# A change to a kernel

A Trainium2 kernel in raw Bass. Each change is traced through the code before it is run; then its result is given, and at the end why.

## The inputs

The reference program's inputs, by name, type and shape:

~~~text
L0_attn_x: float32 [4, 256, 256]
L0_attn_norm1_w: float32 [256]
L0_attn_left_W: float32 [256, 256]
L0_attn_left_b: float32 [256]
L0_attn_right_W: float32 [256, 256]
L0_attn_right_b: float32 [256]
L0_attn_conv_w: float32 [4, 256]
L0_attn_conv_b: float32 [256]
L0_attn_ga_W: float32 [256, 256]
L0_attn_ga_b: float32 [256]
L0_attn_gx_W: float32 [256, 256]
L0_attn_gx_b: float32 [256]
L0_attn_a_param: float32 [256]
L0_attn_out_W: float32 [256, 256]
L0_attn_out_b: float32 [256]
L0_attn_norm2_w: float32 [256]
L0_attn_up1_W: float32 [256, 768]
L0_attn_up1_b: float32 [768]
L0_attn_up2_W: float32 [256, 768]
L0_attn_up2_b: float32 [768]
L0_attn_down_W: float32 [768, 256]
L0_attn_down_b: float32 [256]
L0_ffn_gate_w: float32 [256, 8]
L0_ffn_w1: float32 [8, 256, 1024]
L0_ffn_b1: float32 [8, 1024]
L0_ffn_w2: float32 [8, 1024, 256]
L0_ffn_b2: float32 [8, 256]
L0_c: float32 [4, 256]
L0_wmod: float32 [256, 1536]
~~~

## The kernel

This version passes the check below. Parts that the changes do not touch are left out, as marked.

~~~python
from contextlib import ExitStack
import concourse.bass as bass
from concourse import mybir
ALU = mybir.AluOpType
ACT = mybir.ActivationFunctionType
F32 = mybir.dt.float32
F32R = mybir.dt.float32r
I32 = mybir.dt.int32
BF16 = mybir.dt.bfloat16
P = 128
HT = 512
CAP = 320
class Order:
    def __init__(self):
        self.filled, self.drained, self.at, self.next = [0] * 8, [0] * 8, {}, 0
    def take(self, key, drains=1, bank=None):
        b = self.next if bank is None else bank
        self.next = (b + 1) % 8
        self.filled[b] += 1
        self.at[key] = (b, self.filled[b], self.drained[b])
        self.drained[b] += drains
    def loop(self, key, bank):
        self.at[key] = (bank, self.filled[bank], self.drained[bank])
class Steps:
    def __init__(self, engine, sem):
        self.engine, self.sem, self.n = engine, sem, 0
    def mark(self, ins):
        ins.then_inc(self.sem, 1)
        self.n += 1
        return self.n
    def need(self, n):
        self.engine.wait_ge(self.sem, n)
    def link(self, ins):
        self.need(self.mark(ins))
def adaln_block(nc, I, out):
    B, S, D = I["L0_attn_x"].shape
    H = I["L0_attn_left_W"].shape[1]
    F = I["L0_attn_up1_W"].shape[1]
    _, E = I["L0_ffn_gate_w"].shape
    FE = I["L0_ffn_w1"].shape[2]
    T = B * S
    NH = T // HT
    TT = T // P
    TH = HT // P
    BH = HT // S
    KD, KH, KF, KE = D // P, H // P, F // P, FE // P
    TAPS = I["L0_attn_conv_w"].shape[0]
    PAD = TAPS - 1
    assert KD == 2 and KH == KD and KF == 6 and NH == 2 and BH == 2 and E == 8 and KE == 8
    EPACK = KD * FE
    assert KE * D == EPACK
    names = [("norm1_w", KD), ("left_b", KH), ("right_b", KH), ("conv_w", TAPS * KH), ("conv_b", KH),
             ("ga_b", KH), ("gx_b", KH), ("a_param", KH), ("out_b", KD), ("norm2_w", KD),
             ("up1_b", KF), ("up2_b", KF), ("down_b", KD)]
    row, NV = {}, 0
# ... lines 56 to 70 stand in the diff
                order.take(("gate", hf, m, g))
    def take_out(hf):
# ... lines 73 to 81 stand in the diff
    order.take(("ms2", 0))
    order.take(("rb2", 0), drains=2)
    def take_up(hf, m):
        order.take(("up1", hf, m))
        order.take(("up2", hf, m))
    def take_down(hf):
        for dt in range(KD):
            order.take(("down", hf, dt))
    def take_x2t(hf):
        for p in range(2):
            order.take(("x2t", hf, p), drains=2)
    def take_xh2(hf):
        for dt in range(KD):
            order.take(("xh2", hf, dt), drains=2)
    def take_biases(hf):
        for p in range(2):
            order.take(("b2", hf, p))
    def take_h2t(hf):
        for p in range(2):
            order.take(("h2t", hf, p))
# ... lines 102 to 109 left out
    order.take(("rb2", 1), drains=2)
# ... lines 111 to 124 left out
    order.take(("logits", 0), drains=2)
# ... lines 126 to 131 left out
    order.take(("busy", 1), drains=0)
    take_xh2(1)
    order.take(("logits", 1), drains=2)
# ... lines 135 to 138 left out
    order.take(("busy", 2), drains=0)
# ... lines 140 to 143 left out
    with ctx:
        sem = lambda n: ctx.enter_context(nc.semaphore(n))
        bank = [ctx.enter_context(nc.psum_tensor(f"bank{b}", [P, HT], F32)) for b in range(8)]
        filled = [sem(f"bank_filled{b}") for b in range(8)]
        drained = [sem(f"bank_drained{b}") for b in range(8)]
        SA, CA, GA, SB, CB, GB = range(6)
# ... lines 150 to 167 left out
        mod = new("mod", [2 * 5, B])
# ... lines 169 to 171 left out
        cT = new("cT", [KD, B])
# ... lines 173 to 180 left out
        before = new("before", [E, E])
        earlier, all_ones = new("earlier", [P], BF16), new("all_ones", [P], BF16)
# ... lines 183 to 189 left out
        lru = new("lru", [8, KH])
# ... lines 191 to 216 left out
        square = at("square", o_r1, [KD, T])
# ... lines 218 to 221 left out
        HB = HT * 4
# ... lines 223 to 229 left out
        xhat = at("xhat", o_t + 6 * HB, [TT, D])
# ... lines 231 to 274 left out
        ones = small[:, 0:1]
# ... lines 276 to 278 left out
        def M(which, dt, b):
            return mod[:, 2 * which + dt, b:b + 1]
# ... lines 281 to 285 left out
        x_in = [sem(f"x_in{h}") for h in range(NH)]
        vec_in, c_in, ffn_in = sem("vec_in"), sem("c_in"), sem("ffn_in")
        wmod_in, wmod2_in, wmod3_in, vec2_in = sem("wmod_in"), sem("wmod2_in"), sem("wmod3_in"), sem("vec2_in")
# ... lines 289 to 291 left out
        par_in, softplus_done = sem("par_in"), sem("softplus_done")
        ident_done, consts_done = sem("ident_done"), sem("consts_done")
        silu_done, sigmoid_done = sem("silu_done"), sem("sigmoid_done")
        lru_done = sem("lru_done")
        mv_done, std_done, xhat_done = sem("mv_done"), sem("std_done"), sem("xhat_done")
        square_done, rinv_done = sem("square_done"), sem("rinv_done")
# ... lines 298 to 312 left out
        a_scattered, b_scattered = [sem(f"a_scattered{h}") for h in range(NH)], [sem(f"b_scattered{h}") for h in range(NH)]
# ... lines 314 to 321 left out
        low_kept, low_joined = sem("low_kept"), sem("low_joined")
        eg_hi_done, eg_lo_done = sem("eg_hi_done"), sem("eg_lo_done")
        stored = sem("stored")
        dve_step, pool_step = sem("dve_step"), sem("pool_step")
# ... lines 326 to 332 stand in the diff
        gb_table = nc.dram_tensor("gb_table", (B, D), F32, kind="Internal").ap()
        def overflowed(engine):
            engine.wait_ge(overflow_done, 1)
            return engine.value_load(overflow[0:1, 0:1], min_val=0, max_val=1)
        def load_vectors(engine, some, done):
            for name, k in some:
                v = I["L0_attn_" + name]
                v = v.rearrange("(k p) -> k p", p=P) if name != "conv_w" else v.rearrange("t (k p) -> (t k) p", p=P)
                engine.dma_start(rows[row[name]:row[name] + k, :], v).then_inc(done, 16)
# ... lines 342 to 355 stand in the diff
            sp.dma_start(wmod[:, :, 2 * D:], packed(I["L0_wmod"])[:, :, 2 * D:GB * D]).then_inc(wmod2_in, 16)
            sp.dma_start(wmod_gb[:], packed(I["L0_wmod"])[:, :, GB * D:]).then_inc(wmod3_in, 16)
            load_a(4)
# ... lines 359 to 371 left out
            sp.dma_start(by_expert[:, 0:CAP, 0:D],
                         xr[0:CAP].rearrange("(e c) d -> e c d", e=1).to_broadcast([E, CAP, D])).then_inc(rows_filled, 16)
            sp.dma_start(out_rows[T:T + CAP], xr[0:CAP]).then_inc(spare_in, 16)
            sp.wait_ge(blank_done, 2)
            for k in range(ST):
                n = P if k < ST - 1 else LAST
                sp.dma_start(by_expert[:, k * P:k * P + n, D:DX].rearrange("e p d -> p e d"),
                             blank[0:n, k:k + 1, :].to_broadcast([n, E, EXTRA])).then_inc(blank_in, 16)
# ... lines 380 to 384 left out
            sp.dma_start(gbb[:].rearrange("p b d -> p (b d)"),
                         gb_table.rearrange("(o b) d -> o (b d)", o=1).to_broadcast([P, B * D])).then_inc(gbb_in, 16)
# ... lines 387 to 420 left out
            with sp.Else():
# ... lines 422 to 435 left out
                for hf in range(NH):
                    sp.wait_ge(acc_done, (hf + 1) * TH)
                    sp.dma_start(out_view[:, hf * TH:(hf + 1) * TH, :], acc[:, hf * TH:(hf + 1) * TH, :]).then_inc(stored, 16)
                sp.wait_ge(stored, 16 * NH)
        @block.tensor
        def _(pe):
            def begin(key):
                b, _, need = order.at[key]
                if need:
                    pe.wait_ge(drained[b], need)
                return b, bank[b]
            def end(ins, b):
                ins.then_inc(filled[b], 1)
            def until_drained(key, times=1):
                b, _, before_ = order.at[key]
                pe.wait_ge(drained[b], before_ + times)
            def transposes(key, src, n, rows_, step=P):
                b, ps = begin(key)
                for j in range(n):
                    ins = nc.tensor.transpose(ps[:, j * step:j * step + rows_], src(j), ident[0:rows_, 0:rows_])
                end(ins, b)
            def product(key, w, x, k, n=HT):
                b, ps = begin(key)
                for c in range(k):
                    for t, (l, r) in enumerate(three(w(c), x(c))):
                        ins = nc.tensor.matmul(ps[:, 0:n], l, r, start=(c == 0 and t == 0), stop=(c == k - 1 and t == 2))
                end(ins, b)
                return ins
            def mean_square(key, hf, n):
                b, ps = begin(key)
                for dt in range(KD):
                    pe.wait_ge(square_done, KD * n + dt + 1)
                    for j in range(TH):
                        ins = nc.tensor.matmul(ps[:, j:j + 1], square[:, dt, hf * HT + j * P:hf * HT + (j + 1) * P], ones,
                                               start=(dt == 0 and j == 0), stop=(dt == KD - 1 and j == TH - 1))
                end(ins, b)
            def spread(key, hf):
                b, ps = begin(key)
                for j in range(TH):
                    ins = nc.tensor.matmul(ps[:, j * P:(j + 1) * P], rinv[:, hf, j:j + 1].to_broadcast([P, P]), ident[:],
# ... lines 476 to 481 stand in the diff
            until_drained("cT")
            def modulation(key, js):
                b, ps = begin(key)
                for j in js:
                    for k in range(KD):
                        ins = nc.tensor.matmul(ps[:, j * B:(j + 1) * B], wmod[:, k, j * P:(j + 1) * P], cT[:, k, :],
                                               start=(k == 0), stop=(k == KD - 1))
                end(ins, b)
            pe.wait_ge(wmod_in, 16)
            modulation("mod_a", range(2 * KD))
            def x_blocks(key, hf, src):
                for dt in range(KD):
# ... lines 494 to 508 stand in the diff
                    ins = nc.tensor.matmul(ps[:], raw_a[:, n, c, m * P:(m + 1) * P], x[:, c, hs[hf]], start=(c == 0), stop=(c == KD - 1))
                end(ins, b)
            def wm(n, k):
# ... lines 512 to 518 left out
            def side(name, n, hf):
                until_drained(("rb", hf), 2)
                pe.wait_ge(a_in[n], 16)
                for m in range(KH):
                    whole_product((name, hf, m), n, m, xn, hf)
            def stay_busy(key, w, n):
                b, ps = begin(key)
                for k in range(n):
# ... lines 527 to 536 stand in the diff
                    pe.wait_ge(a_in[2 + g], 16)
                for m in range(KH):
                    for g in range(2):
                        whole_product(("gate", hf, m, g), 2 + g, m, u, hf)
# ... lines 541 to 543 left out
                    whole_product(("out", hf, dt), 4, dt, y_all, hf)
            def mean_square2(hf):
                mean_square(("ms2", hf), hf, hf + 2)
            def spread2(hf):
# ... lines 548 to 557 stand in the diff
                ins = nc.tensor.matmul(ps[0:B, 0:D], cT[:, k, :], wmod_gb[:, k, :], start=(k == 0), stop=(k == KD - 1))
            end(ins, b)
            pe.wait_ge(ffn_in, 16 * 3)
            transposes("b1", lambda j: rows_e[0:E * KE, :], 1, E * KE)
# ... lines 562 to 572 left out
            def down(hf, dts=range(KD)):
                wm_ready(3)
                for dt in dts:
                    w, v = wm(2, KF)(dt), split_of(v_hi, v_lo, hf)
                    b, ps = begin(("down", hf, dt))
                    for c in range(KF):
                        pe.wait_ge(v_hi_done, KF * hf + c + 1)
                        pe.wait_ge(v_lo_done, KF * hf + c + 1)
                        for t, (l, r) in enumerate(three(w(c), v(c))):
# ... lines 582 to 594 left out
            def xhat2_blocks(hf):
                pe.wait_ge(xhat_done, hf + 3)
                for dt in range(KD):
                    transposes(("xh2", hf, dt), lambda j: xhat2[:, j, dt * P:(dt + 1) * P], TH, P)
            def logits(hf):
                b, ps = begin(("logits", hf))
                for dt in range(KD):
                    until_drained(("xh2", hf, dt), 2)
# ... lines 603 to 627 left out
            def second_biases(hf):
                until_drained(("cwT", hf))
# ... lines 630 to 672 left out
            def all_experts():
                pe.wait_ge(h2_hi, NH * KD)
                pe.wait_ge(h2_lo, NH * KD)
                with pe.Fori(0, E) as e:
                    pe.wait_ge(e1_hi_done, e + 1)
                    pe.wait_ge(e1_lo_done, e + 1)
                    for n in range(NH * KE):
                        hf, f = n // KE, n % KE
                        b, _, need = order.at[("s1", n % 4)]
                        pe.wait_ge(drained[b], e * (NH * KE // 4) + need + n // 4)
# ... lines 683 to 688 left out
                    for t8 in range(TT):
                        hf = t8 // TH
                        if t8 % TH == 0:
                            pe.wait_ge(eg_hi_done, e * NH * KE + (hf + 1) * KE)
                            pe.wait_ge(eg_lo_done, e * NH * KE + (hf + 1) * KE)
                        b, _, need = order.at[("rest", t8 % 4)]
                        pe.wait_ge(drained[b], e * (TT // 4) + need + t8 // 4)
# ... lines 696 to 706 left out
            def first_layer(e):
# ... lines 708 to 712 left out
                for f in range(KE):
                    b, _, need = order.at[("s1", f % 4)]
                    pe.wait_ge(drained[b], e * (KE // 4) + need + f // 4)
# ... lines 716 to 719 left out
            def second_layer(e):
# ... lines 721 to 724 left out
                for k, n in slot_tiles:
                    b, _, need = order.at[("rest", 2 + k % 2)]
                    per = 1 if k % 2 else 2
                    pe.wait_ge(drained[b], e * per + need + k // 2)
# ... lines 729 to 740 left out
            with pe.If(ov == 0):
                for j in range(2):
                    b, _, need = order.at[("rest", j)]
                    pe.wait_ge(drained[b], need)
# ... lines 745 to 757 left out
        def _(act):
            def full(key):
                b, n, _ = order.at[key]
                act.wait_ge(filled[b], n)
                return b, bank[b]
            def until_drained(key, times=1):
                b, _, before_ = order.at[key]
                act.wait_ge(drained[b], before_ + times)
            hs = [slice(h * HT, (h + 1) * HT) for h in range(NH)]
            act.dma_start(c_row[0:B, :], I["L0_c"]).then_inc(c_in, 16)
# ... lines 768 to 773 stand in the diff
            def m_hi(n):
                act.wait_ge(m_in[n], 16)
                nc.scalar.activation(wm_hi[:, n], raw_m[:, n], ACT.Copy).then_inc(wm_hi_done, 1)
            def ln_root(n):
                hf = (n - 1) % NH
                act.wait_ge(mv_done, n)
                nc.scalar.activation(std[:, hf * TH:(hf + 1) * TH], mv[:, hf * TH:(hf + 1) * TH, 1], ACT.Sqrt,
                                     bias=eps_ln).then_inc(std_done, 1)
            def squares(hf, key, times):
                for dt in range(KD):
                    until_drained((key, hf, dt), times)
                    nc.scalar.activation(square[:, dt, hs[hf]], hT[:, dt, hs[hf]], ACT.Square).then_inc(square_done, 1)
            def mean_root(key, hf):
                b, ps = full(key)
                nc.scalar.activation(rms[:, hf, :], ps[:, 0:TH], ACT.Sqrt, bias=eps_rms, scale=1.0 / D).then_inc(drained[b], 1)
            def hi_of_n(hf, key):
# ... lines 790 to 808 stand in the diff
                n = hf * KH + m
                b, ps = full(("right", hf, m))
                nc.scalar.activation(rbuf[:, n, :, PAD:], ps[:].rearrange("p (b s) -> p b s", b=BH), ACT.Identity,
                                     bias=C("right_b", m)).then_inc(drained[b], 1)
                nc.scalar.activation(u[:, m, hs[hf]], ps[:], ACT.Identity, bias=lru[:, 7, m:m + 1],
                                     scale=C("conv_w", PAD * KH + m)).then_inc(drained[b], 1)
            def left(hf):
                for m in range(KH):
                    b, ps = full(("left", hf, m))
                    nc.scalar.activation(gel[:, m, hs[hf]], ps[:], ACT.Gelu, bias=C("left_b", m)).then_inc(drained[b], 1)
            def gate_functions(hf, m):
                for g, bias in enumerate(("ga_b", "gx_b")):
                    b, ps = full(("gate", hf, m, g))
                    nc.scalar.activation(tmp[:, 4 * g + hf * KH + m, :], ps[:], ACT.Sigmoid, bias=C(bias, m)).then_inc(drained[b], 1)
            def decays(hf):
                for k in range(hf * KH, (hf + 1) * KH):
                    m = k % KH
                    until_drained(("gate", hf, m, 0))
                    nc.scalar.activation(tmp[:, 8 + k, :], tmp[:, k, :], ACT.Exp, scale=lru[:, 5, m:m + 1]).then_inc(lru_out, 1)
                    act.wait_ge(lru_out, 2 * k + 1)
                    nc.scalar.activation(tmp[:, k, :], tmp[:, k, :], ACT.Tanh, scale=lru[:, 6, m:m + 1]).then_inc(lru_out, 1)
# ... lines 830 to 832 left out
                    nc.scalar.activation(tmp[:, k, :], tmp[:, k, :], ACT.Sqrt).then_inc(root_out, 1)
            def keep_x(hf):
                for dt in range(KD):
                    b, ps = full(("xr", hf, dt))
# ... lines 837 to 844 stand in the diff
            decays(0)
            right(1, 0)
            right(1, 1)
            roots(0)
            left(1)
# ... lines 850 to 852 left out
            squares(0, "out", 1)
# ... lines 854 to 857 left out
            def v_hi_of(n):
                until_drained(("up2", n // KF, n % KF))
                nc.scalar.activation(v_hi[:, n % KF, hs[n // KF]], v_tile[n % 4], ACT.Copy).then_inc(v_hi_done, 1)
            def up_gelu(n):
                b, ps = full(("up1", n // KF, n % KF))
                if n >= 4:
                    until_drained(("up2", (n - 4) // KF, (n - 4) % KF))
                nc.scalar.activation(g_tile[n % 4], ps[:], ACT.Gelu, bias=C("up1_b", n % KF)).then_inc(drained[b], 1)
                if n >= 1:
                    v_hi_of(n - 1)
            def keep_x2(hf):
                for p in range(2):
                    until_drained(("x2t", hf, p))
# ... lines 871 to 877 left out
            def numerators(hf):
                ts = slice(hf * TH, (hf + 1) * TH)
                until_drained(("logits", hf), 2)
# ... lines 881 to 926 left out
            def all_experts():
# ... lines 928 to 933 left out
                with act.Fori(0, E) as e:
# ... lines 935 to 938 left out
                    for n in range(NH * KE):
                        hf, f = n // KE, n % KE
                        b, base, before_ = order.at[("s1", n % 4)]
                        act.wait_ge(filled[b], e * (NH * KE // 4) + base + n // 4 + 1)
                        act.wait_ge(g_free, e * NH * KE + n + 1)
                        nc.scalar.activation(g_raw[:, n % 4, :], bank[b][:], ACT.Gelu,
                                             bias=b1_now[:, f:f + 1]).then_inc(drained[b], 1)
                        act.wait_ge(drained[b], e * (NH * KE // 4) + before_ + n // 4 + 1)
# ... lines 947 to 955 left out
            def own_gelu(e, f):
# ... lines 957 to 961 left out
                nc.scalar.activation(own_raw[:, f % 4, :], bank[b][:, 0:CAP], ACT.Gelu, bias=b1c[:, g:g + 1]).then_inc(drained[b], 1)
# ... lines 963 to 995 left out
        def _(dve):
            st = Steps(dve, dve_step)
            def full(key):
                b, n, _ = order.at[key]
                dve.wait_ge(filled[b], n)
                return b, bank[b]
            def until_drained(key, times=1):
                b, _, before_ = order.at[key]
                dve.wait_ge(drained[b], before_ + times)
            hs = [slice(h * HT, (h + 1) * HT) for h in range(NH)]
            nc.vector.memset(small[:, 0:1], 1.0).then_inc(consts_done, 1)
            nc.vector.memset(small[:, 1:2], 1e-5)
            nc.vector.memset(small[:, 2:3], 1e-8).then_inc(consts_done, 1)
            pads = st.mark(nc.vector.memset(rbuf[:, :, :, 0:PAD], 0.0))
            for e in range(E):
                slot_base_ready = st.mark(nc.vector.memset(slot_base[:, e:e + 1], float(e * T + 1)))
            dve.sem_inc(g_free, 4)
            def ln_stats(tile):
                for j, src in tile:
                    last = nc.vector.bn_stats(stat[:, j, :], src)
                st.link(last)
# ... lines 1017 to 1019 left out
            def ln_apply(tile, dst, n, empties=None, first=0):
                hf = (n - 1) % NH
                dve.wait_ge(std_done, n)
                st.link(nc.vector.reciprocal(rstd[:, hf * TH:(hf + 1) * TH], std[:, hf * TH:(hf + 1) * TH]))
                for k, (j, src) in enumerate(tile):
                    last = nc.vector.tensor_scalar(dst[:, j - first, :], src, mv[:, j, 0:1], rstd[:, j:j + 1], ALU.subtract, ALU.mult)
                    if empties and k % 2 == 1:
                        last.then_inc(drained[empties[k // 2]], 1)
                return last
            def x_tiles(hf):
                return [(j, x_tok[:, j, :]) for j in range(hf * TH, (hf + 1) * TH)]
            dve.wait_ge(sigmoid_done, 1)
            nc.vector.tensor_tensor(c_row[0:B, :], c_row[0:B, :], c_sig[0:B, :], ALU.mult).then_inc(silu_done, 1)
            dve.wait_ge(x_in[0], 16)
            ln_stats(x_tiles(0))
            b, ps = full("cT")
# ... lines 1036 to 1044 stand in the diff
                st.link(nc.vector.reciprocal(lru[:, 2, :], lru[:, 2, :]))
                st.link(nc.vector.tensor_tensor(lru[:, 2, :], lru[:, 2, :], lru[:, 1, :], ALU.mult))
                st.link(nc.vector.tensor_tensor(lru[:, 3, :], lru[:, 2, :], lru[:, 2, :], ALU.mult))
                SERIES = 9
                st.link(nc.vector.tensor_scalar(lru[:, 4, :], lru[:, 3, :], 1.0 / (2 * SERIES + 1), None, ALU.mult))
                for k in range(SERIES - 1, 0, -1):
                    st.link(nc.vector.scalar_tensor_tensor(out=lru[:, 4, :], in0=lru[:, 4, :], scalar=1.0 / (2 * k + 1), in1=lru[:, 3, :],
                                                           op0=ALU.add, op1=ALU.mult))
                st.link(nc.vector.scalar_tensor_tensor(out=lru[:, 4, :], in0=lru[:, 4, :], scalar=1.0, in1=lru[:, 2, :], op0=ALU.add, op1=ALU.mult))
                st.link(nc.vector.tensor_scalar(lru[:, 3, :], a_par, 0.0, 0.5, ALU.max, ALU.mult))
# ... lines 1055 to 1066 stand in the diff
                    for q in range(BH):
                        bb = hf * BH + q
# ... lines 1069 to 1074 stand in the diff
            nc.vector.tensor_copy(cols[:], ps[:, 0:NV]).then_inc(drained[b], 1)
            def rms_inverse(key, hf, n):
                until_drained(key)
                nc.vector.reciprocal(rinv[:, hf, :], rms[:, hf, :]).then_inc(rinv_done, 1)
            def rms_apply(key, hf, src, w):
                b, ps = full(key)
                for dt in range(KD):
                    until_drained((src[0], hf, dt), src[1])
                for dt in range(KD):
                    ins = nc.vector.scalar_tensor_tensor(out=xn[:, dt, hs[hf]], in0=hT[:, dt, hs[hf]], scalar=C(w, dt), in1=ps[:],
                                                         op0=ALU.mult, op1=ALU.mult)
                    ins.then_inc(drained[b], 1)
                until_drained(key, 2)
            def rms_lo(key, hf, n):
                b, _, _ = order.at[key]
                for dt in range(KD):
                    dve.wait_ge(n_hi_done, KD * (n - 1) + dt + 1)
# ... lines 1092 to 1101 stand in the diff
            def conv(n):
                hf, m = n // KH, n % KH
                until_drained(("right", hf, m), 2)
                for k in range(PAD):
                    ins = nc.vector.scalar_tensor_tensor(
                        out=u[:, m, hs[hf]].rearrange("p (b s) -> p b s", b=BH), in0=rbuf[:, n, :, k:k + S],
                        scalar=C("conv_w", k * KH + m), in1=u[:, m, hs[hf]].rearrange("p (b s) -> p b s", b=BH),
                        op0=ALU.mult, op1=ALU.add)
                    if k < PAD - 1:
                        st.link(ins)
# ... lines 1112 to 1119 stand in the diff
                nc.vector.tensor_tensor(wm_lo[:, n], raw_m[:, n], wm_hi[:, n].bitcast(F32), ALU.subtract).then_inc(wm_lo_done, 1)
                done_m.append(n)
            done_m = []
            m_lo(0)
            m_lo(1)
            def bounded(g, s1, s2):
                st.mark(nc.vector.tensor_scalar(s1, g, 0.0, 2.0, ALU.is_ge, ALU.mult))
                st.link(nc.vector.tensor_scalar(s2, g, -1.0, None, ALU.mult))
                st.link(nc.vector.tensor_tensor(s2, s2, g, ALU.max))
                st.link(nc.vector.tensor_scalar(s2, s2, 0.25, None, ALU.max))
                st.link(nc.vector.scalar_tensor_tensor(out=g, in0=s1, scalar=-1.0, in1=s2, op0=ALU.add, op1=ALU.mult))
            def u_of(k):
                return ui[:, k % KH, hs[k // KH]]
            def inputs(hf):
                for k in range(hf * KH, (hf + 1) * KH):
                    until_drained(("gate", hf, k % KH, 1))
                    last = st.mark(nc.vector.tensor_tensor(u_of(k), u[:, k % KH, hs[k // KH]], tmp[:, 4 + k, :], ALU.mult))
                return last
            def recur(k):
                dve.wait_ge(root_out, k + 1)
                st.link(nc.vector.scalar_tensor_tensor(out=tmp[:, k, :], in0=tmp[:, 8 + k, :], scalar=1.0, in1=tmp[:, k, :],
                                                       op0=ALU.add, op1=ALU.mult))
                st.link(nc.vector.tensor_tensor(u_of(k), u_of(k), tmp[:, k, :], ALU.mult))
                for q in range(BH):
# ... lines 1144 to 1146 left out
                until_drained(("left", k // KH, k % KH))
                nc.vector.tensor_tensor(y_all[:, k % KH, hs[k // KH]], gel[:, k % KH, hs[k // KH]], u_of(k), ALU.mult).then_inc(y_done, 1)
            def x1_of(hf):
                for dt in range(KD):
                    b, ps = full(("out", hf, dt))
                    nc.vector.scalar_tensor_tensor(out=hT[:, dt, hs[hf]], in0=ps[:], scalar=C("out_b", dt), in1=hT[:, dt, hs[hf]],
                                                   op0=ALU.add, op1=ALU.add).then_inc(drained[b], 1)
# ... lines 1154 to 1157 left out
            nc.vector.tensor_copy(mod[:, 2 * GA:2 * GB, :], ps[:, 2 * GA * B:2 * GB * B].rearrange("p (j b) -> p j b", b=B)).then_inc(drained[b], 1)
            until_drained("mod_b")
# ... lines 1160 to 1178 left out
            def v_of(n):
                hf, m = n // KF, n % KF
                until_drained(("up1", hf, m))
# ... lines 1182 to 1184 left out
                nc.vector.scalar_tensor_tensor(out=v_tile[n % 4], in0=ps[:], scalar=C("up2_b", m), in1=g_tile[n % 4],
                                               op0=ALU.add, op1=ALU.mult).then_inc(drained[b], 1)
            def x2_of(hf):
                for dt in range(KD):
                    b, ps = full(("down", hf, dt))
                    nc.vector.scalar_tensor_tensor(out=tmp[:, 2 + dt, :], in0=ps[:], scalar=C("down_b", dt), in1=hT[:, dt, hs[hf]],
                                                   op0=ALU.add, op1=ALU.add).then_inc(drained[b], 1)
                    until_drained(("down", hf, dt))
                    for q in range(BH):
                        bb = hf * BH + q
                        xs = xT[:, dt, bb * S:(bb + 1) * S]
                        ins = nc.vector.scalar_tensor_tensor(out=xs, in0=tmp[:, 2 + dt, q * S:(q + 1) * S], scalar=M(GA, dt, bb), in1=xs,
                                                             op0=ALU.mult, op1=ALU.add)
                        ins.then_inc(x2_done if q else x2_half, 1)
# ... lines 1199 to 1204 left out
            def second_norm(hf):
                tiles = x2_tiles(hf)
                ln_apply(tiles, xhat2, hf + 3, [order.at[("x2t", hf, p)][0] for p in range(2)], first=hf * TH)
                until_drained(("x2t", hf, 0))
                until_drained(("x2t", hf, 1))
                dve.sem_inc(xhat_done, 1)
            def centre(hf):
# ... lines 1212 to 1215 left out
                until_drained(("logits", hf))
# ... lines 1217 to 1220 left out
            def choose(hf):
# ... lines 1222 to 1242 left out
                nc.vector.tensor_tensor(h2_rows[:, ts, D:D + E], rt[:, 3, ts, :], across(big[:, ts]), ALU.mult).then_inc(top_done, 1)
                nc.vector.tensor_tensor(rt[:, 5, ts, :], rt[:, 3, ts, :], across(big[:, ts]), ALU.mult).then_inc(top_done, 1)
            def slots(hf):
# ... lines 1246 to 1253 left out
                nc.vector.tensor_tensor(slot, ps[:, 0:TH * E].rearrange("p (t e) -> p t e", e=E),
                                        slot_base[:].rearrange("p (t e) -> p t e", t=1).to_broadcast([P, TH, E]), ALU.add).then_inc(drained[b], 1)
                until_drained(("places", hf))
# ... lines 1257 to 1259 left out
                nc.vector.scalar_tensor_tensor(out=slot_a[:, ts], in0=both[:, ts], scalar=-1.0, in1=high[:, ts], op0=ALU.add, op1=ALU.subtract).then_inc(slots_done, 1)
                nc.vector.tensor_scalar(slot_b[:, ts], high[:, ts], -1.0, None, ALU.add).then_inc(slots_done, 1)
# ... lines 1262 to 1280 left out
            until_drained(("xr", 0, 0))
            until_drained(("xr", 0, 1))
# ... lines 1283 to 1295 left out
            until_drained(("xr", 1, 0))
            until_drained(("xr", 1, 1))
# ... lines 1298 to 1304 left out
            for hf in range(NH):
                for k in range(2):
                    p = 2 * hf + k
                    until_drained(("b2", hf, k))
                    until_drained(("h2t", hf, k))
                    until_drained(("x2t", hf, 1), 2)
# ... lines 1311 to 1316 left out
                    nc.vector.tensor_tensor(x2_tok[:, 2 * p:2 * p + 2, :], x2_tok[:, 2 * p:2 * p + 2, :], bits, ALU.add).then_inc(rest_done, 1)
# ... lines 1318 to 1320 left out
            with dve.If(ov == 0):
# ... lines 1322 to 1330 left out
                def keep_y(e, k):
# ... lines 1332 to 1340 left out
                    if n < P:
                        dve.wait_ge(low_kept, e + 1)
                        nc.vector.tensor_tensor(y_tok[e % 2][0:n, k, :], rows_of_y, low_rows[0:n, :], ALU.add).then_inc(low_joined, 1)
                        dve.wait_ge(low_joined, e + 1)
                        rows_of_y = y_tok[e % 2][0:n, k, :]
                    nc.vector.scalar_tensor_tensor(out=y_tok[e % 2][0:n, k, :], in0=rows_of_y, scalar=meta[0:n, e, k, e:e + 1],
                                                   in1=gb_rows[e % 2][0:n, k, :], op0=ALU.mult, op1=ALU.mult).then_inc(drained[b], 1)
# ... lines 1348 to 1364 left out
            with dve.Else():
                st.n = at_branch
                nc.vector.memset(acc[:], 0.0).then_inc(acc_turn, 1)
                for hf in range(NH):
# ... lines 1369 to 1371 left out
                with dve.Fori(0, E) as e:
                    for n in range(NH * KE):
                        hf, f = n // KE, n % KE
                        dve.wait_ge(eg_hi_done, e * NH * KE + n + 1)
                        nc.vector.tensor_tensor(g_lo[:, f, hs[hf]], g_raw[:, n % 4, :], g_hi[:, f, hs[hf]].bitcast(F32), ALU.subtract).then_inc(eg_lo_done, 1)
                        dve.wait_ge(eg_lo_done, e * NH * KE + n + 1)
                        dve.sem_inc(g_free, 1)
                    for t8 in range(TT):
# ... lines 1380 to 1382 left out
                        nc.vector.scalar_tensor_tensor(out=acc[:, t8, :], in0=bank[b][:, 0:D], scalar=rt[:, 5, t8, bass.ds(e, 1)],
                                                       in1=acc[:, t8, :], op0=ALU.mult, op1=ALU.add).then_inc(drained[b], 1)
                        dve.wait_ge(drained[b], e * (TT // 4) + before_ + t8 // 4 + 1)
                        dve.sem_inc(acc_turn, 1)
                for t in range(TT):
                    st.link(nc.vector.tensor_tensor(acc[:, t, :], acc[:, t, :], gbb[:, t * P // S, :], ALU.mult))
                    nc.vector.tensor_tensor(acc[:, t, :], acc[:, t, :], x2_tok[:, t, :], ALU.add).then_inc(acc_done, 1)
# ... lines 1390 to 1400 stand in the diff
            nc.gpsimd.affine_select(out=earlier[:], in_=earlier[:], compare_op=ALU.is_gt, fill=0.0, base=0,
                                    pattern=[[1, P]], channel_multiplier=-1).then_inc(consts2_done, 1)
            nc.gpsimd.memset(before[:], 1.0).then_inc(pool_step, 1)
# ... lines 1404 to 1409 left out
            def until_drained(key, times=1):
                b, _, before_ = order.at[key]
                pool.wait_ge(drained[b], before_ + times)
            def lo(dst, whole, hi, done):
                nc.gpsimd.tensor_tensor(dst, whole, hi.bitcast(F32), ALU.subtract).then_inc(done, 1)
            pool.wait_ge(conv_done, NH * KH)
            marks = h2_rows[:].bitcast(I32)
            nc.gpsimd.iota(marks[:, :, D + E:D + E + 1], [[P, TT], [1, 1]], base=0, channel_multiplier=1).then_inc(marks_done, 1)
            nc.gpsimd.iota(marks[:, :, D + E + 1:DX], [[1, TT // (S // P)], [0, S // P]], base=0, channel_multiplier=0).then_inc(marks_done, 1)
            for n in range(NH * KF):
# ... lines 1420 to 1424 left out
            def to_experts(hf):
                for p in range(2):
                    until_drained(("h2t", hf, p))
# ... lines 1428 to 1442 left out
            with pool.If(ov == 0):
# ... lines 1444 to 1454 left out
                def add_y(e):
                    if e >= 1:
                        pool.wait_ge(y_added[(e - 1) % 2], 16 * ST * ((e - 1) // 2 + 1))
                    for k, n in spans:
                        b, _, before_ = order.at[("rest", 2 + k % 2)]
                        pool.wait_ge(drained[b], before_ + e * (1 if k % 2 else 2) + k // 2 + 1)
                        nc.gpsimd.indirect_dma_start(out_rows, bass.IndirectOffsetOnAxis(ap=ids[0:n, e, k, E:E + 1], axis=0),
                                                     y_tok[e % 2][0:n, k, :], None, compute_op=ALU.add).then_inc(y_added[e % 2], 16)
# ... lines 1463 to 1492 left out
~~~

## The check

Each version is built for the chip and then run in the instruction-level simulator with its race detector on. The run must end, and the outputs must be finite and agree with the reference within bounds. A version can fail by a data race, a semaphore race, a deadlock, NaN or inf, wrong values, a read of memory that it has not written, or a refusal by the build. The simulator fills memory that was never written with NaN and refuses most reads of bytes that still belong to an earlier tile. The race detector takes semaphore waits and drains, with what follows from them, as order. Queue order serves between TensorE's matmuls and transposes, except in the row-tile case below; on another engine it does not order a compute instruction's write after an earlier compute instruction's read, whatever the distance. It also counts as data races, when nothing orders them, two engines on one PSUM bank and 32-partition quadrant, reads included; two matmuls from different row tiles of one tiling mode into one bank and quadrant; and two Pool instructions in which different Q7 cores both read or both write the same 16 partitions, the cores being counted from each operand's start partition. A wait on an engine's compute instruction covers its earlier compute instructions. Most reads of SBUF or PSUM bytes last written under another tensor's name are refused, padding included.

## Change 1, to the kernel above

~~~diff
--- before.py
+++ after.py
@@ -56,15 +56,24 @@
     for n, k in names:
         row[n], NV = NV, NV + k
     order = Order()
-    for key in ["cT", "mod_a", ("xh", 0, 0), ("xh", 0, 1), ("ms", 0), "vec", ("rb", 0), ("xh", 1, 0), ("xh", 1, 1)]:
-        order.take(key, drains=2 if key[0] in ("xh", "rb") else 1)
+    order.take(("warm", 0), drains=0)
+    order.take("cT")
+    order.take("mod_a")
+    for dt in range(KD):
+        order.take(("xh", 0, dt), drains=2)
+    order.take(("warm", 1), drains=0)
+    order.take(("ms", 0))
+    order.take("vec")
+    order.take(("rb", 0), drains=2)
+    order.take(("warm", 2), drains=0)
     def take_side(side, hf):
         for m in range(KH):
             order.take((side, hf, m), drains=2 if side == "right" else 1)
     take_side("right", 0)
+    for dt in range(KD):
+        order.take(("xh", 1, dt), drains=2)
+    take_side("left", 0)
     order.take(("ms", 1))
-    take_side("left", 0)
-    order.take(("rb", 1), drains=2)
     def take_gates(hf):
         for m in range(KH):
             for g in range(2):
@@ -73,9 +82,11 @@
         for dt in range(KD):
             order.take(("out", hf, dt))
     take_gates(0)
+    order.take(("rb", 1), drains=2)
+    order.take("mod_b")
     take_side("right", 1)
     take_side("left", 1)
-    for key in ["mod_b", "gb", "b1"]:
+    for key in ["gb", "b1"]:
         order.take(key)
     take_gates(1)
     take_out(0)
@@ -326,7 +337,7 @@
         acc_done = sem("acc_done")
         g_free, acc_turn = sem("g_free"), sem("acc_turn")
         bias_done, gb_bounded, gbb_in = sem("bias_done"), sem("gb_bounded"), sem("gbb_in")
-        abs_done, x2_half = sem("abs_done"), sem("x2_half")
+        abs_done, x2_half, mod_ready = sem("abs_done"), sem("x2_half"), sem("mod_ready")
         def three(m, n):
             return ((m[0], n[0]), (m[0], n[1]), (m[1], n[0]))
         x_rows = nc.dram_tensor("x_rows", (E * T, DX), F32, kind="Internal").ap()
@@ -342,14 +353,18 @@
         block = ctx.enter_context(nc.Block())
         @block.sync
         def _(sp):
-            for hf in range(NH):
+            def load_tokens(hf):
                 sp.dma_start(x_tok[:, hf * TH:(hf + 1) * TH, :], x_view[:, hf * TH:(hf + 1) * TH, :]).then_inc(x_in[hf], 16)
             def load_a(n):
                 sp.dma_start(raw_a[:, n], packed(I["L0_attn_" + first[n][0] + "_W"])).then_inc(a_in[n], 16)
             def load_m(n):
                 sp.dma_start(raw_m[:, n].rearrange("p (k n) -> p k n", k=KF if second[n] == "down" else KD),
                              packed(I["L0_attn_" + second[n] + "_W"])).then_inc(m_in[n], 16)
-            for n in range(4):
+            load_tokens(0)
+            load_vectors(sp, names[8::2], vec_in)
+            load_a(0)
+            load_tokens(1)
+            for n in range(1, 4):
                 load_a(n)
             load_m(0)
             load_m(1)
@@ -476,6 +491,13 @@
                                            start=True, stop=True)
                 end(ins, b)
             hs = [slice(h * HT, (h + 1) * HT) for h in range(NH)]
+            def warm(key, n):
+                b, ps = begin(key)
+                for k in range(n):
+                    ins = nc.tensor.matmul(ps[:], ones.to_broadcast([P, P]), ones.to_broadcast([P, HT]), start=True, stop=True)
+                end(ins, b)
+            pe.wait_ge(consts_done, 2)
+            warm(("warm", 0), 3)
             pe.wait_ge(ident_done, 2)
             pe.wait_ge(silu_done, 1)
             transposes("cT", lambda j: c_row[0:B, j * P:(j + 1) * P], KD, B, step=B)
@@ -494,15 +516,14 @@
                     transposes((key, hf, dt), lambda j: src[:, hf * TH + j, dt * P:(dt + 1) * P], TH, P)
             pe.wait_ge(xhat_done, 1)
             x_blocks("xh", 0, xhat)
-            pe.wait_ge(consts_done, 2)
+            warm(("warm", 1), 1)
             mean_square(("ms", 0), 0, 0)
             pe.wait_ge(vec_in, 16 * len(names[0::2]))
             pe.wait_ge(vec2_in, 16 * len(names[1::2]))
             transposes("vec", lambda j: rows[0:NV, :], 1, NV)
             pe.wait_ge(rinv_done, 1)
             spread(("rb", 0), 0)
-            pe.wait_ge(xhat_done, 2)
-            x_blocks("xh", 1, xhat)
+            warm(("warm", 2), 1)
             def whole_product(key, n, m, x, hf):
                 b, ps = begin(key)
                 for c in range(KD):
@@ -527,10 +548,10 @@
                     ins = nc.tensor.matmul(ps[:], w[:, 0:P], w[:, 0:HT], start=True, stop=True)
                 end(ins, b)
             side("right", 0, 0)
+            pe.wait_ge(xhat_done, 2)
+            x_blocks("xh", 1, xhat)
+            side("left", 1, 0)
             mean_square(("ms", 1), 1, 1)
-            side("left", 1, 0)
-            pe.wait_ge(rinv_done, 2)
-            spread(("rb", 1), 1)
             def gates(hf):
                 pe.wait_ge(conv_done, KH * (hf + 1))
                 for g in range(2):
@@ -548,10 +569,12 @@
                 pe.wait_ge(rinv_done, hf + 3)
                 spread(("rb2", hf), hf)
             gates(0)
+            pe.wait_ge(rinv_done, 2)
+            spread(("rb", 1), 1)
+            pe.wait_ge(wmod2_in, 16)
+            modulation("mod_b", range(2 * GA, 2 * GB))
             side("right", 0, 1)
             side("left", 1, 1)
-            pe.wait_ge(wmod2_in, 16)
-            modulation("mod_b", range(2 * GA, 2 * GB))
             pe.wait_ge(wmod3_in, 16)
             b, ps = begin("gb")
             for k in range(KD):
@@ -768,6 +791,7 @@
             act.dma_start(wmod[:, :, 0:2 * D], packed(I["L0_wmod"])[:, :, 0:2 * D]).then_inc(wmod_in, 16)
             act.dma_start(a_col[:].rearrange("p (k o) -> p k o", o=1), I["L0_attn_a_param"].rearrange("(k p o) -> p k o", p=P, o=1),
                           allow_slow_non_contiguous=True).then_inc(par_in, 16)
+            load_vectors(act, names[0:8:2], vec_in)
             act.wait_ge(consts_done, 2)
             act.wait_ge(c_in, 16)
             nc.scalar.activation(c_sig[0:B, :], c_row[0:B, :], ACT.Sigmoid).then_inc(sigmoid_done, 1)
@@ -790,19 +814,25 @@
                 for dt in range(KD):
                     until_drained(key, dt + 1)
                     nc.scalar.activation(n_hi[:, dt, hs[hf]], xn[:, dt, hs[hf]], ACT.Copy).then_inc(n_hi_done, 1)
+            def squares_of(hf, key, scale, shift):
+                act.wait_ge(mod_ready, 1)
+                for dt in range(KD):
+                    b, ps = full((key, hf, dt))
+                    for q in range(BH):
+                        bb = hf * BH + q
+                        ins = nc.scalar.activation(square[:, dt, bb * S:(bb + 1) * S], ps[:, q * S:(q + 1) * S], ACT.Square,
+                                                   scale=M(scale, dt, bb), bias=M(shift, dt, bb))
+                    ins.then_inc(square_done, 1)
             ln_root(1)
-            act.wait_ge(abs_done, 1)
-            nc.scalar.activation(lru[:, 1, :], lru[:, 1, :], ACT.Sigmoid).then_inc(abs_done, 1)
-            load_vectors(act, names[0::2], vec_in)
+            squares_of(0, "xh", CA, SA)
             act.dma_start(rows_e[0:E * KE, :], I["L0_ffn_b1"].rearrange("e (k p) -> (e k) p", p=P)).then_inc(ffn_in, 16)
             act.dma_start(gate_w[:], packed(I["L0_ffn_gate_w"])).then_inc(ffn_in, 16)
             act.dma_start(b2_row[0:E, :], I["L0_ffn_b2"]).then_inc(ffn_in, 16)
-            squares(0, "xh", 2)
             ln_root(2)
             mean_root(("ms", 0), 0)
             m_hi(0)
-            m_hi(1)
-            squares(1, "xh", 2)
+            act.wait_ge(abs_done, 1)
+            nc.scalar.activation(lru[:, 1, :], lru[:, 1, :], ACT.Sigmoid).then_inc(abs_done, 1)
             until_drained("vec")
             act.wait_ge(lru_done, 1)
             def right(hf, m):
@@ -837,8 +867,10 @@
                     nc.scalar.activation(xT[:, dt, hs[hf]], ps[:], ACT.Copy).then_inc(drained[b], 1)
             right(0, 0)
             right(0, 1)
+            squares_of(1, "xh", CA, SA)
+            left(0)
             mean_root(("ms", 1), 1)
-            left(0)
+            m_hi(1)
             gate_functions(0, 0)
             gate_functions(0, 1)
             act.wait_ge(softplus_done, 1)
@@ -1036,9 +1068,6 @@
             nc.vector.tensor_copy(cT[:], ps[:, 0:KD * B].rearrange("p (k b) -> p k b", k=KD)).then_inc(drained[b], 1)
             ln_apply(x_tiles(0), xhat, 1).then_inc(xhat_done, 1)
             a_par = a_col[:]
-            dve.wait_ge(par_in, 16)
-            st.link(nc.vector.tensor_scalar(lru[:, 1, :], a_par, -1.0, None, ALU.mult))
-            nc.vector.tensor_tensor(lru[:, 1, :], lru[:, 1, :], a_par, ALU.min).then_inc(abs_done, 1)
             def softplus():
                 dve.wait_ge(abs_done, 2)
                 st.link(nc.vector.tensor_scalar(lru[:, 2, :], lru[:, 1, :], -1.0, 2.0, ALU.mult, ALU.add))
@@ -1055,12 +1084,11 @@
                 st.link(nc.vector.tensor_tensor(lru[:, 3, :], lru[:, 3, :], lru[:, 4, :], ALU.add))
                 st.link(nc.vector.tensor_scalar(lru[:, 5, :], lru[:, 3, :], -16.0, None, ALU.mult))
                 nc.vector.tensor_scalar(lru[:, 6, :], lru[:, 3, :], 8.0, None, ALU.mult).then_inc(softplus_done, 1)
-            softplus()
             b, ps = full("mod_a")
             nc.vector.tensor_copy(mod[:, 0:2 * KD, :], ps[:, 0:2 * KD * B].rearrange("p (j b) -> p j b", b=B)).then_inc(drained[b], 1)
             until_drained("mod_a")
-            scales = st.mark(nc.vector.tensor_scalar(mod[:, 2 * CA:2 * CA + 2, :], mod[:, 2 * CA:2 * CA + 2, :], 1.0, None, ALU.add))
-            st.need(scales)
+            nc.vector.tensor_scalar(mod[:, 2 * CA:2 * CA + 2, :], mod[:, 2 * CA:2 * CA + 2, :], 1.0, None, ALU.add).then_inc(mod_ready, 1)
+            dve.wait_ge(mod_ready, 1)
             def modulate(key, hf, scale, shift):
                 for dt in range(KD):
                     b, ps = full((key, hf, dt))
@@ -1069,6 +1097,9 @@
                         nc.vector.tensor_scalar(hT[:, dt, bb * S:(bb + 1) * S], ps[:, q * S:(q + 1) * S],
                                                 M(scale, dt, bb), M(shift, dt, bb), ALU.mult, ALU.add).then_inc(drained[b], 1)
             modulate("xh", 0, CA, SA)
+            dve.wait_ge(par_in, 16)
+            st.link(nc.vector.tensor_scalar(lru[:, 1, :], a_par, -1.0, None, ALU.mult))
+            nc.vector.tensor_tensor(lru[:, 1, :], lru[:, 1, :], a_par, ALU.min).then_inc(abs_done, 1)
             dve.wait_ge(x_in[1], 16)
             ln_stats(x_tiles(1))
             b, ps = full("vec")
@@ -1092,10 +1123,9 @@
                     ins = nc.vector.tensor_tensor(n_lo[:, dt, hs[hf]], xn[:, dt, hs[hf]], n_hi[:, dt, hs[hf]].bitcast(F32), ALU.subtract)
                     ins.then_inc(n_lo_done, 1)
             rms_inverse(("ms", 0), 0, 1)
-            ln_apply(x_tiles(1), xhat, 2).then_inc(xhat_done, 1)
             until_drained("vec")
             rms_apply(("rb", 0), 0, ("xh", 2), "norm1_w")
-            modulate("xh", 1, CA, SA)
+            ln_apply(x_tiles(1), xhat, 2).then_inc(xhat_done, 1)
             st.link(nc.vector.tensor_tensor(lru[:, 0, :], cols[:, row["right_b"]:row["right_b"] + KH],
                                             cols[:, row["conv_w"] + PAD * KH:row["conv_w"] + TAPS * KH], ALU.mult))
             nc.vector.tensor_tensor(lru[:, 7, :], lru[:, 0, :], cols[:, row["conv_b"]:row["conv_b"] + KH], ALU.add).then_inc(lru_done, 1)
@@ -1112,8 +1142,10 @@
                 ins.then_inc(conv_done, 1)
             st.need(pads)
             conv(0)
+            conv(1)
+            modulate("xh", 1, CA, SA)
+            softplus()
             rms_inverse(("ms", 1), 1, 2)
-            conv(1)
             rms_apply(("rb", 1), 1, ("xh", 2), "norm1_w")
             def m_lo(n):
                 dve.wait_ge(wm_hi_done, len(done_m) + 1)
@@ -1390,11 +1422,11 @@
         @block.gpsimd
         def _(pool):
             hs = [slice(h * HT, (h + 1) * HT) for h in range(NH)]
-            load_vectors(pool, names[1::2], vec2_in)
             nc.gpsimd.memset(ident[:], 0.0).then_inc(ident_done, 1)
             pool.wait_ge(ident_done, 1)
             nc.gpsimd.affine_select(out=ident[:], in_=ident[:], compare_op=ALU.not_equal, fill=1.0, base=0,
                                     pattern=[[-1, P]], channel_multiplier=1).then_inc(ident_done, 1)
+            load_vectors(pool, names[1::2], vec2_in)
             nc.gpsimd.memset(all_ones[:], 1.0).then_inc(consts2_done, 1)
             nc.gpsimd.memset(earlier[:], 1.0).then_inc(consts2_done, 1)
             pool.wait_ge(consts2_done, 2)
~~~

### Trace

1. Hunks in diff order:
   - `order`: adds three `warm` keys (drains=0) and moves `xh 1`, `left 0`, `ms 1`, `rb 1` and `mod_b`, which shifts the banks.
   - Semaphore `mod_ready` is added.
   - SP: token loads are split, and `names[8::2]` is loaded on `vec_in`.
   - PE: `warm` is defined and called; `xh 1`, `left`, `ms 1`, `rb 1` and `mod_b` are reordered.
   - ACT: `names[0:8:2]` is loaded on `vec_in`; new `squares_of` reads the `xh` banks with scale and bias from `mod`; the sigmoid of `lru[:,1]` and `m_hi(1)` move later.
   - DVE: `abs_done` work, `softplus`, `modulate(1)`, `ln_apply(2)` and `conv(1)` move; `mod_ready` is incremented.
   - Pool: the vector loads come after the `ident` instructions.

2. Banks by hand, from `take` with `next` starting at 0.
   - warm0 b0, cT b1, mod_a b2, xh00 b3, xh01 b4, warm1 b5, ms0 b6, vec b7.
   - rb0 b0, warm2 b1, right00 b2, right01 b3, xh10 b4, xh11 b5, left00 b6, left01 b7.
   - ms1 b0, gates(0) b1 to b4, rb1 b5, mod_b b6, right10 b7, right11 b0, left10 b1, left11 b2, gb b3, b1 b4.
   - PE issues in the same order: warm0, cT, mod_a, xh0, warm1, ms0, vec, rb0, warm2, right0, xh1, left0, ms1, gates(0), rb1, mod_b, right1, left1. The `filled` counts therefore match.

3. Does a `warm` with no drain break a later `begin`? rb0 on b0 has need 0, so PE overwrites bank 0 with no wait. Only PE touched that bank, and queue order serves between TensorE instructions outside row tiles. warm2 on b1 has need 1, which is the cT copy by DVE. xh11 on b5 follows warm1 with need 0. These close. The operand `ones` is `small[:, 0:1]`, written by the memset that `consts_done` counts; `pe.wait_ge(consts_done, 2)` now stands before the first `warm`, and its old place before `ms 0` is covered by that earlier wait on PE.

4. Vector loads: `names` has 13 entries, so `names[0::2]` has 7. SP takes 8, 10, 12 (3) and ACT takes 0, 2, 4, 6 (4). PE waits 16 * 7 = 112, the full sum, so no partial count can meet it. `vec2_in` keeps its 6 loads. Nothing fails here.

5. Does `abs_done` still pair? DVE increments it to 1 after `modulate("xh", 0)`. ACT waits for 1 after `m_hi(0)` and raises it to 2. DVE's `softplus`, now after `modulate("xh", 1)`, waits for 2. The min's input `lru[:, 1, :]` is ordered by `st.link`, and `par_in` is still waited first. The pairing holds.

6. Deadlock question, walking the three engines.
   - DVE fills `mod`, sets `mod_ready`, modulates xh0, does the statistics of half 1, copies vec, then waits for ms0's root.
   - ACT: `squares_of(0)` needs mod_ready and filled b3, b4. Then `ln_root(2)` needs the half-1 statistics, which DVE does before it needs ms0. `mean_root(ms0)` follows.
   - PE: right01 on b3 needs xh00 drained twice; xh10 on b4 needs xh01 drained twice. Both come from `modulate("xh", 0)`, long before. `xhat_done` 2 comes from DVE after `rms_apply(rb0)`, which needs only rb0.
   - DVE `conv(0)`, `conv(1)` wait for right0, which PE issues before xh1. `modulate(1)` then waits for xh1.
   - ms1 needs square_done 4, from `squares_of(1)` on ACT after right(0). `left(0)` on ACT needs left0, issued on PE before ms1. gates(0) needs conv_done 2, already given. rb1 on b5 needs xh11 drained twice and rinv_done 2.
   No cycle is visible. mod_b's copy stands after lines 1154 to 1157, which are left out; bank 6 is next wanted by a gate of half 1, and whether that reaches DVE in time is not settled by the printed lines.

7. Do both engines of the `xh` work touch one bank at one time? The new ACT code is
   `b, ps = full((key, hf, dt))` then `nc.scalar.activation(square[...], ps[:, q * S:(q + 1) * S], ACT.Square, ...)`.
   `full` on ACT is only `act.wait_ge(filled[b], n)`. The DVE code in `modulate` is `b, ps = full((key, hf, dt))` then `nc.vector.tensor_scalar(hT[...], ps[:, q * S:(q + 1) * S], ...).then_inc(drained[b], 1)`, whose `full` likewise waits only on `filled[b]`.
   First trip, hf 0, dt 0: both read bank 3, all 128 partitions, columns 0 to 255, after filled[3] reaches 1. Second trip, q = 1: columns 256 to 511 of the same bank. dt 1: bank 4. Half 1: banks 4 and 5.

8. Could `mod_ready` order them? DVE increments it and then waits for it itself before `modulate`; ACT waits for 1. After that value both are released together. Neither waits on anything of the other: the removed `squares(0, "xh", 2)` contained `until_drained((key, hf, dt), times)`, which put ACT after DVE's two drains, and `squares_of` has no such wait. `modulate` has no wait on `square_done`.

9. Could another chain order them for half 0? ACT reaches `squares_of(0)` after `ln_root(1)`, which needs only mv_done 1, and the wait on mod_ready. DVE's later work comes after its reads and gives ACT nothing before the squares. For half 1, ACT is past `right(0, 1)` and DVE past `conv(1)`; the wait there is DVE on ACT's `right` drains, not on the squares of xh1. So bank 4 of xh10 is again read by both after one `filled` value.

10. Are two reads harmless? The Trainium skill's PSUM page says that ScalarE and VectorE reading one bank and 32-partition quadrant at once raise `PSUM_COLLISION`, read against read included, and colliding readers mostly get wrong data. The stated check counts this pair as a data race.

11. Is the later reuse of those banks ordered against ACT's undrained reads? right01 on b3 and xh10 on b4 come after ms0 on PE, whose `pe.wait_ge(square_done, KD * n + dt + 1)` covers the ACT reads (both q, since the increment is on the last one of each dt). For half 1, gate (0,1,1) on b4 and rb1 on b5 come after ms1, which waits for square_done 4. Reuse is safe; only the concurrent readers are unordered.

12. Values and rules: Square of `ps * scale + bias` equals hT squared. `M(...)` is a [P, 1] fp32 operand, legal on ScalarE, and `mod_ready` comes after both the mod_a copy and the add of 1.0. Nothing wrong in value.

13. Weighing: the unordered ACT and DVE reads of bank 3 come early and hold on every schedule, because no wait joins them. No earlier build refusal or deadlock was seen. The forecast is a data race on the `xh` PSUM banks.

Verdict before the run: it fails with a data race (chance of passing: 4 in 100).

### Result

The version failed with a data race.

~~~text
PsumBankConflict: PSUM bank conflict (core 0): Activation READ(bank3) and the earlier DVE READ(bank3) both use PSUM bank 3, partitions 0-31, and nothing orders them: the earlier instruction is DVE instruction #31 and engine Activation is only synchronized with DVE instructions through #29.
Prior Instruction I-3349 : DVE TensorScalarPtr out=[dt.float32@hT_81_set+256:[[2048, 128], [1, 256]]] in=[dt.float32@bank3_set+256:[[512, 128], [1, 256]], dt.float32@mod_55_set+9:[[40, 128], [1, 1]], dt.float32@mod_55_set+1:[[40, 128], [1, 1]]] op0=AluOpType.mult reverse0=False op1=AluOpType.add reverse1=False apply_transpose=False is_tensor_scalar_addr=False is_scalar_tensor_tensor=False is_tensor_tensor_scan=False negate_second_output=False  update:S[bank_drained3]++1
Current Instruction I-2503 : ACT Activation wait:S[bank_filled3]>=1 out=[dt.float32@square_92_set:[[2048, 128], [1, 256]]] in=[dt.float32@bank3_set:[[512, 128], [1, 256]], dt.float32@mod_55_set:[[40, 128], [1, 1]], dt.float32@mod_55_set+8:[[40, 128], [1, 1]], 0] func=ActivationFunctionType.Square 
~~~

## Trying a fix

Steps 7 to 9 found it: ACT's first Square reads bank3 once `bank_filled3` is 1, ordered only through DVE #29, while DVE #31 is `modulate`'s second read. Each `squares_of` read must follow both drains of its bank, in both halves; waiting on ACT keeps its PSUM source.

~~~diff
--- before.py
+++ after.py
@@ -819,4 +819,5 @@
                 for dt in range(KD):
                     b, ps = full((key, hf, dt))
+                    until_drained((key, hf, dt), BH)
                     for q in range(BH):
                         bb = hf * BH + q
~~~

Two drains per bank put ACT after both DVE reads in all four `xh` blocks. PE still reuses these banks only after `square_done`, through `ms 0` or `ms 1`. No cycle appears: `conv(1)` needs only `right(0, 1)`, which ACT finishes before `squares_of(1)`. Remaining risks are the left-out order around `mod_b` on bank 6, and memory shared by `square` with other tensors, which a first fault may have hidden. Chance of passing: 77 in 100.

The patched version passed the check.

The run confirms that no conflict, deadlock or wrong value remains in the check; the patched version was not run on a chip. The patch cures the fault at both halves and keeps the PSUM source. The word "must" before the patch is too strict: the rule asks only for an order, and DVE after ACT would also be one. It gives up the overlap of ACT's and DVE's reads of one block, though ACT can still square one block while DVE modulates the next. The half-1 wait was not tested alone. The forecast's doubts about `mod_b` and shared memory rested on left-out lines; neither showed.

## Why change 1 failed

Two engines that use one PSUM bank and quadrant need a wait, or a chain of waits, that orders their accesses, even when both read and the columns differ. The rule comes from the message and from the Trainium skill's PSUM page. Before the change, `squares` read `hT` in SBUF, after `until_drained((key, hf, dt), times)`, so ScalarE did not touch the `xh` banks.

A chip is harmed when the reads overlap: that page reports `PSUM_COLLISION` and mostly wrong data for ScalarE and VectorE reading one bank and quadrant.

The trace in hindsight. The trace's forecast was right. Steps 7 to 10 decided it.

Step 6 is false where it says of `rms_apply` on rb0 that it "needs only rb0": it also runs `until_drained((src[0], hf, dt), src[1])`, that is two drains each of ("xh", 0, 0) and ("xh", 0, 1). DVE makes those itself earlier, so the conclusion stands.

The banks of step 2 and the 3 + 4 = 7 loads of step 4 recount correctly. Step 6 left open mod_b's copy, behind left-out lines; the patched version keeps that order and passed, which settles the deadlock doubt for that run. The half-1 conflict of step 9 was not run separately, since the run stopped at bank 3; the patch guards it.

To carry over. When an engine's input moves from an SBUF copy to the PSUM bank that another engine is still reading, check that a wait orders the two readers. A shared wait on the bank's fill does not, and on trn2 reads by ScalarE and VectorE of one bank and quadrant that overlap in time collide even at different columns.
